# A change to a kernel

A Trainium2 kernel in raw Bass. Each change is traced through the code before it is run; then its result is given, and at the end why.

## The inputs

From the reference program:

~~~python
kernel_name = 'mk_audio_tower_d4_tok_aud1d256_r4_574c9d'
~~~

The reference program's inputs, by name, type and shape:

~~~text
x: float32 [64, 4000]
L0_attn_Wq: float32 [64, 64]
L0_attn_bq: float32 [64]
L0_attn_Wk: float32 [64, 64]
L0_attn_bk: float32 [64]
L0_attn_Wv: float32 [64, 64]
L0_attn_bv: float32 [64]
L0_attn_Wo: float32 [64, 64]
L0_attn_bo: float32 [64]
L0_ffn_Wr: float32 [64, 8]
L0_ffn_br: float32 [8]
L0_ffn_W1: float32 [8, 64, 128]
L0_ffn_b1: float32 [8, 128]
L0_ffn_W2: float32 [8, 128, 64]
L0_ffn_b2: float32 [8, 64]
L0_ffn_gamma: float32 [64]
L0_ffn_beta: float32 [64]
L1_attn_W_Q: float32 [64, 64]
L1_attn_W_K: float32 [64, 64]
L1_attn_W_V: float32 [64, 64]
L1_ffn_ln1_w: float32 [64]
L1_ffn_ln2_w: float32 [64]
L1_ffn_wq: float32 [64, 64]
L1_ffn_wk: float32 [32, 64]
L1_ffn_wv: float32 [32, 64]
L1_ffn_wo: float32 [64, 64]
L1_ffn_router_w: float32 [8, 64]
L1_ffn_w1: float32 [8, 170, 64]
L1_ffn_w2: float32 [8, 64, 170]
L1_ffn_w3: float32 [8, 170, 64]
L2_attn_W_embed: float32 [3, 192, 64]
L2_attn_b_embed: float32 [3, 192]
L2_attn_W_out: float32 [64, 192]
L2_attn_b_out: float32 [64]
L2_ffn_attention_mask: float32 [8, 1, 1, 1024]
L2_ffn_wr: float32 [64, 1]
L2_ffn_br: float32 [1]
L2_ffn_w1: float32 [64, 256]
L2_ffn_b1: float32 [256]
L2_ffn_w2: float32 [256, 64]
L2_ffn_b2: float32 [64]
L3_attn_Wqkv: float32 [64, 1536]
L3_attn_Wout: float32 [512, 64]
L3_attn_bout: float32 [64]
L3_ffn_gate_w: float32 [64, 8]
L3_ffn_gate_b: float32 [8]
L3_ffn_w1: float32 [8, 64, 256]
L3_ffn_b1: float32 [8, 256]
L3_ffn_w2: float32 [8, 256, 64]
L3_ffn_b2: float32 [8, 64]
~~~

## The kernel

This version passes the check below. Parts that the changes do not touch are left out, as marked.

~~~python
import math
from contextlib import ExitStack
import numpy as np
import concourse.bass as bass
from concourse import mybir
F32 = mybir.dt.float32
BF16 = mybir.dt.bfloat16
ALU = mybir.AluOpType
ACT = mybir.ActivationFunctionType
AX = mybir.AxisListType
BATCH, SAMPLES = 64, 4000
C = 64
POINTS = 4 * (SAMPLES - 1) + 1
T = (POINTS - 64) // 64 + 1
PT = 125
OFF = T - PT
ROWS = (OFF, PT)
PAIRS = BATCH // 2
EXPERTS = 8
NEG = -1.0e30
# ... lines 21 to 26 stand in the diff
    "att0.loaded": 2,
    "att0.m_done": 2,
    "att0.max_ready": 8,
    "att0.mean_stored": 2,
    "att0.qm_ready": 2,
    "att0.s_done": 8,
# ... lines 33 to 44 left out
    "att1.s_done": 8,
    "att1.st_done": 8,
    "att1.stored": 2,
    "att1.vec": 4,
    "att2.const_loaded": 5,
# ... lines 50 to 67 stand in the diff
    "att3.scaled": 16,
    "att3.stored": 2,
    "att3.v0_ready": 2,
    "att3.v1_ready": 2,
    "att3.v_done": 2,
# ... lines 73 to 121 left out
class Event:
# ... lines 123 to 126 left out
        self.per = PER.get(self.key, 1)
# ... lines 128 to 130 left out
    def one(self):
        self.fired += 1
        return self.sem, self.unit
    def after(self, i, k=None):
        k = self.per - 1 if k is None else k
        return self.sem, (i * self.per + (self.per + k + 2)) * self.unit
    def before(self, i):
        return self.sem, (i * self.per + (self.per + 1)) * self.unit
    def lagging(self, i):
        return self.sem, (i * self.per + 1) * self.unit
    def latest(self, i):
        return self.after(i, (self.fired - 1) % self.per)
# ... lines 143 to 146 left out
        self.per = PER.get(self.key, 1)
        self.fired = 0
    def one(self, u):
        self.fired += 1
        return self.sems[u], 16
    def after(self, n, u):
        return self.sems[u], (n - u) * (8 * self.per) + 16 * self.per + self.start
    def lagging(self, n, u):
        return self.sems[u], (n - u) * (8 * self.per) + 16
class Stage:
# ... lines 157 to 162 left out
    def __exit__(self, *e):
# ... lines 164 to 168 left out
        sems = [x for s in self.events.values() for x in (s.sems if isinstance(s, TransferEvents) else [s.sem])]
# ... lines 170 to 172 left out
    def event(self, name, dma=False, bodies=1):
        s = self.events[name] = Event(self.nc, self.name, name, 16 if dma else 1)
        s.loops = bodies
        return s
    def transfers(self, name, bodies=BODIES, start=16):
# ... lines 178 to 180 left out
    def sb(self, name, shape, dt=F32):
        return self.ctx.enter_context(self.nc.sbuf_tensor(f"{self.name}_{name}", shape, dt))
    def held(self, engine):
        gate = self.gates.get(engine.engine)
        if gate is None:
            gate = self.gates[engine.engine] = self.nc.alloc_semaphore(
                name=f"{self.name}_held_{len(self.gates)}")
        engine.sem_inc(gate, 1)
# ... lines 189 to 204 left out
def load_pair(sp, tile, dram, i, width=C):
# ... lines 206 to 209 left out
def store_pair(sp, dram, tile, i, width=C):
# ... lines 211 to 214 left out
class Norm:
    def __init__(self, st, rows, groups, bodies=1, name="norm"):
# ... lines 217 to 222 left out
        self.expo = st.sb(name + "_exponent", [rows, groups])
# ... lines 224 to 227 left out
    def center(self, v, i, x, chain):
        v.reduce_sum(self.sum[:, :], x, AX.X).then_inc(*chain.one())
        v.wait_ge(*chain.latest(i))
        v.tensor_scalar(self.sum[:, :], self.sum[:, :], -1.0 / C, None, ALU.mult).then_inc(*chain.one())
        v.wait_ge(*chain.latest(i))
        v.tensor_tensor(self.xc[:, :, :], x, bc(self.sum[:, :], C), ALU.add).then_inc(*self.centered.one())
    def scale(self, v, i, k, x, out, eps, chain):
# ... lines 235 to 252 left out
def stage_tokenizer(nc, A, h):
# ... lines 254 to 262 left out
    with Stage(nc, "tok") as st:
# ... lines 264 to 276 left out
        bias = st.sb("bias", [128, 4])
        pI = st.psum("pI", [128, 2, 512])
        pM = st.psum("pM", [128, 2, 512])
        const_loaded = st.event("const_loaded", dma=True)
# ... lines 281 to 295 left out
        with st.block() as block:
# ... lines 297 to 353 left out
            def _(a):
                a.wait_ge(*memset_done.after(0))
                for s in range(SLOTS):
                    if s < GROUPS:
# ... lines 358 to 364 left out
                        a.activation(gauss[:, u, :], gauss[:, u, :], ACT.Exp, bias=bias[:, 2:3],
                                     scale=-0.5).then_inc(*kernels_done.one())
# ... lines 367 to 439 left out
def pipelined(engine, front, main, steps=None):
# ... lines 441 to 448 left out
class HalfNorm:
    def __init__(self, st, bodies, name="norm", rows=PT, groups=4, ways=1, about=True):
# ... lines 451 to 457 left out
        self.expo = st.sb(name + "_exponent", shape)
# ... lines 459 to 496 left out
    def scale(self, g, n, out, way=0):
# ... lines 498 to 500 left out
def waves(engine, parts, steps, period=2):
# ... lines 502 to 517 left out
def since(n, first):
    return not isinstance(n, int) or n >= first
def upto(n):
    return min(n, PAIRS - 1) if isinstance(n, int) else n
def streamed(sp, ahead, keep, store, lead=4):
# ... lines 523 to 539 left out
    def __init__(self, st, twice=False, tiles=2, rows=PT):
        self.st, self.twice = st, twice
        self.tiles = tiles
# ... lines 543 to 545 left out
        self.xT = st.sb("xT", [C + 1, 2, 2, T])
        self.H1 = st.sb("H1", [rows, 2, tiles, 2, C])
        self.ident = st.sb("ident", [128, 128])
        self.norm = Norm(st, rows, 2 * tiles, bodies=BODIES)
        self.pX = st.psum("pX", [C * (1 + twice), 2, 256])
        self.const_loaded = st.event("const_loaded", dma=True)
# ... lines 552 to 557 left out
        self.xT_ready = st.event("xT_ready", bodies=BODIES)
        self.h_ready = st.event("h_ready", bodies=BODIES)
# ... lines 560 to 563 left out
    def stream(self, sp, src, dst, beside=None, after=None):
# ... lines 565 to 611 left out
    def transpose(self, pe, n, u):
        pe.wait_ge(*self.xn_ready.after(n))
        pe.wait_ge(*self.xT_ready.before(n))
        self.st.held(pe)
        transpose_rows(pe, self.pX, self.xn[:, u, :, :, :], self.ident).then_inc(*self.xT_done.one())
# ... lines 617 to 621 left out
        ins = self.norm.scale(v, n, 0, self.norm.xc[:, :, :], g4(self.xn[:, u, :, :, 0:C]), 1e-5, self.front_vec)
# ... lines 623 to 635 left out
def const(sp, signal, dst, src):
    sp.dma_start(dst, src).then_inc(*signal.one())
# ... lines 638 to 647 left out
        self.earlier = st.sb("rank_earlier", [rows, EXPERTS * EXPERTS])
# ... lines 649 to 664 left out
def stage_attention0(nc, A, h, mean_dram):
    H, D = 4, 16
    DV = D + 1
    ROOM = 128 // H
    STEPS = 8
    WAVES = 8
    with Stage(nc, "att0") as st:
        norm = HalfNorm(st, bodies=WAVES)
# ... lines 673 to 677 left out
        ident = st.sb("ident", [128, 128])
        ident16 = st.sb("ident16", [128, 128], BF16)
# ... lines 680 to 682 left out
        wo = st.sb("wo", [2 * C, 2 * C])
        bqk = st.sb("bqk", [128, 2])
        bv = st.sb("bv", [PT, 2 * H * DV])
        bo = st.sb("bo", [PT, C])
        xT = st.sb("xT", [2 * C, 2, T])
        qT = st.sb("qT", [128, 2, 2, T])
        kT = st.sb("kT", [128, 2, 2, T])
        qmT = st.sb("qmT", [128, 2, T])
        V = st.sb("V", [PT, 2, 2, 2 * H, 32])
# ... lines 692 to 696 left out
        oT = st.sb("oT", [2 * C, T])
        mean = st.sb("mean", [2 * C, 2 * PAIRS])
        pX = st.psum("pX", [128, 512])
        pQ = st.psum("pQ", [128, 2, 512])
        pS = st.psum("pS", [PT, 4, 512])
        pO = st.psum("pO", [128, 512])
        const_loaded = st.event("const_loaded", dma=True)
# ... lines 704 to 1007 left out
        ident = st.sb("ident", [128, 128])
# ... lines 1009 to 1027 left out
        const_loaded = st.event("const_loaded", dma=True)
# ... lines 1029 to 1131 left out
def stage_ffn0(nc, A, h, extra, gates, chosen):
    E, F = EXPERTS, 128
    STEPS, PERIOD, WAVES = 4, 8, 16
    with Stage(nc, "ffn0") as st:
        norm = HalfNorm(st, bodies=WAVES)
# ... lines 1137 to 1139 left out
        ident = st.sb("ident", [128, 128])
# ... lines 1141 to 1145 left out
        xT = st.sb("xT", [2 * C, T])
        hT = st.sb("hT", [F, 2, 2, T])
        yT = st.sb("yT", [2 * C, T])
# ... lines 1149 to 1154 left out
        scaled = st.sb("scaled", [PT, 4, C])
# ... lines 1156 to 1160 left out
        const_loaded = st.event("const_loaded", dma=True)
        memset_done = st.event("memset_done")
        loaded = st.transfers("loaded", bodies=WAVES)
        weights = st.transfers("weights", bodies=WAVES)
# ... lines 1165 to 1389 left out
LOW = T + PT
def stage_retention1(nc, A, h):
    STEPS, WAVES, ROUNDS = 4, 4, 6
    with Stage(nc, "ret1") as st:
        norm = HalfNorm(st, bodies=WAVES)
# ... lines 1395 to 1398 left out
        ident = st.sb("ident", [128, 128])
# ... lines 1400 to 1402 left out
        xT = st.sb("xT", [2 * C, T])
        turn = st.sb("turn", [2 * C, 2, 2, T])
        qkT = st.sb("qkT", [2 * C, 2, T])
        V = st.sb("V", [PT, 2, 2, 2, C])
# ... lines 1407 to 1411 left out
        pO = st.psum("pO", [PT, 512])
        const_loaded = st.event("const_loaded", dma=True)
# ... lines 1414 to 1569 left out
def stage_attention1(nc, A, h, hx_dram, flatT_dram, mix_dram):
    H, D, KV = 4, 16, 2
# ... lines 1572 to 1574 left out
    STEPS, PERIOD, WAVES = 8, 4, 12
    with Stage(nc, "att1") as st:
        norm = HalfNorm(st, bodies=WAVES, ways=2)
# ... lines 1578 to 1583 left out
        ident = st.sb("ident", [128, 128])
        ident16 = st.sb("ident16", [128, 128], BF16)
        mask = st.sb("mask", [PT, 2, LOW])
        mask16 = st.sb("mask16", [PT, 2, LOW], BF16)
        wqk = st.sb("wqk", [2 * C, 4, 128])
        wv = st.sb("wv", [2 * C, 2 * KV * D])
        wo = st.sb("wo", [2 * C, 2 * C])
# ... lines 1591 to 1594 left out
        xT = st.sb("xT", [2 * C, 2, T])
        turn = st.sb("turn", [128, 2, 2, 2, T])
        qT = st.sb("qT", [128, 2, 2, T])
        kT = st.sb("kT", [128, PERIOD, 2, T])
        qmT = st.sb("qmT", [128, 2, T])
        V = st.sb("V", [PT, 2, 2, 2 * KV, 32])
# ... lines 1601 to 1604 left out
        of = st.sb("of", [PT, 4 * H, D])
        oT = st.sb("oT", [2 * C, T])
# ... lines 1607 to 1619 left out
        pQ = st.psum("pQ", [128, 2, 512])
        pS = st.psum("pS", [PT, 4, 512])
        pO = st.psum("pO", [128, 512])
        const_loaded = st.event("const_loaded", dma=True)
# ... lines 1624 to 2091 left out
        self.st = st
# ... lines 2093 to 2097 left out
    def split(self, e, n, u, x):
        top, low = slice(0, C), slice(C, 2 * C)
        hm, hl, rest = (y.rearrange("c (b t) -> c b t", b=2) for y in (self.hm[:, u, :], self.hl[:, u, :],
                                                                       self.rest[:, :]))
        def link(ins):
            ins.then_inc(*self.chain.one())
            e.wait_ge(*self.chain.latest(n))
            self.st.held(e)
        e.wait_ge(*self.ready.before(n))
        self.st.held(e)
        link(e.tensor_copy(hl, x))
        link(e.tensor_tensor(rest, x, hl, ALU.subtract))
        link(e.tensor_copy(hm[top], hl[top]))
        link(e.tensor_copy(hm[low], rest[low]))
        link(e.tensor_tensor(rest[low], rest[low], hm[low], ALU.subtract))
        e.tensor_copy(hl[low], rest[low]).then_inc(*self.ready.one())
# ... lines 2114 to 2126 left out
        ident = st.sb("ident", [128, 128])
# ... lines 2128 to 2131 left out
        yT = st.sb("yT", [2 * C, T])
# ... lines 2133 to 2135 left out
        const_loaded = st.event("const_loaded", dma=True)
# ... lines 2137 to 2143 left out
        y_done = st.event("y_done", bodies=BODIES)
        yT_ready = st.event("yT_ready", bodies=BODIES)
        turned = st.event("turned", bodies=BODIES)
        h_ready = st.event("h_ready", bodies=BODIES)
# ... lines 2148 to 2227 left out
                    def outputs(first):
                        if first == 0:
                            pe.wait_ge(*yT_ready.before(n))
                        pe.wait_ge(*hid_ready.after(n))
                        st.held(pe)
                        for k in range(first, first + NCH // 2):
                            for b in range(2):
                                ins = pe.matmul(pY[b * C:(b + 1) * C, 0:T], w2[:, k, :], hT[:, u, k, b, :],
                                                start=(k == 0), stop=(k == NCH - 1))
                        if first:
                            ins.then_inc(*y_done.one())
# ... lines 2239 to 2282 left out
def stage_attention2(nc, A, h):
    TH, HEADS, W = T // 3, 3, 192
    WC = W // 2
    SCALE = C ** -0.5
    STEPS, WAVES = 4, 6
    GR = 2 * HEADS
    EVEN = TH // 16 * 16
    with Stage(nc, "att2") as st:
        norm = HalfNorm(st, bodies=WAVES, rows=TH, groups=GR)
# ... lines 2292 to 2295 left out
        ident = st.sb("ident", [128, 128])
        we = st.sb("we", [WC, HEADS, 2, C])
        be = st.sb("be", [WC, HEADS, 2])
        wo = st.sb("wo", [WC, 2, C])
        bo = st.sb("bo", [TH, C])
# ... lines 2301 to 2303 left out
        bias = st.sb("bias", [TH, HEADS, 2, C])
        xT = st.sb("xT", [2 * C, 2, T])
        AT = st.sb("AT", [2 * C, 2, HEADS, TH])
        V = st.sb("V", [TH, 2, 2, HEADS * C])
# ... lines 2308 to 2310 left out
        PTr = st.sb("PTr", [TH, GR * TH])
# ... lines 2312 to 2318 left out
        pP = st.psum("pP", [TH, 512])
        pO = st.psum("pO", [TH, 512])
        const_loaded = st.event("const_loaded", dma=True)
        memset_done = st.event("memset_done")
        folded = st.event("folded")
        weights = st.event("weights")
# ... lines 2325 to 2339 left out
        with st.block() as block:
# ... lines 2341 to 2417 left out
            def _(pe):
                pe.wait_ge(*const_loaded.after(0))
                for hd in range(HEADS):
                    for b in range(2):
                        r = slice(b * C, (b + 1) * C)
                        at = slice(hd * C, (hd + 1) * C)
# ... lines 2424 to 2477 left out
                def ends(n, u, step):
# ... lines 2479 to 2485 left out
                    if step == 2:
# ... lines 2487 to 2490 left out
                        for b in range(2):
                            for hd in range(HEADS):
                                g = b * HEADS + hd
                                at = (2 * hd + b) * C
# ... lines 2495 to 2499 left out
            def _(a):
# ... lines 2501 to 2510 left out
                def soft(n, u, step):
                    if step == 1:
# ... lines 2513 to 2516 left out
                        for b in range(2):
                            for hd in range(HEADS):
                                g = b * HEADS + hd
                                ins = a.activation(P[:, u, g, :], pS[:, b, hd * TH:(hd + 1) * TH], ACT.Exp,
                                                   bias=nb[:, g:g + 1], accum_out=den[:, u, hd, b:b + 1])
# ... lines 2522 to 2575 left out
def stage_depths2(nc, A, h):
    F, KEEP = 256, int(0.5 * T) - 1
    STEPS, WAVES, ROUNDS = 4, 4, 6
    with Stage(nc, "mod2") as st:
        norm = HalfNorm(st, bodies=WAVES)
# ... lines 2581 to 2584 left out
        ident = st.sb("ident", [128, 128])
# ... lines 2586 to 2592 left out
        xT = st.sb("xT", [2 * C, T])
# ... lines 2594 to 2599 left out
        yT = st.sb("yT", [2 * C, T])
# ... lines 2601 to 2608 left out
        const_loaded = st.event("const_loaded", dma=True)
# ... lines 2610 to 2618 left out
        with st.block() as block:
# ... lines 2620 to 2651 left out
            def _(g):
                g.wait_ge(*memset_done.after(0))
                def pre(n, u, step):
# ... lines 2655 to 2660 left out
                    if step == 3:
# ... lines 2662 to 2664 left out
                        norm.scale(g, n, g4(xn[:, u, :, :, :])).then_inc(*xn_ready.one())
# ... lines 2666 to 2681 left out
            def _(pe):
# ... lines 2683 to 2709 left out
                def main(n, u, step):
# ... lines 2711 to 2720 left out
                    if step == 1:
                        pe.wait_ge(*hid_ready.after(n))
                        pe.wait_ge(*yT_ready.before(n))
# ... lines 2724 to 2728 left out
                        ins.then_inc(*y_done.one())
                    if step == 2:
                        pe.wait_ge(*yT_ready.after(n))
# ... lines 2732 to 2735 left out
                        ins.then_inc(*turned.one())
                waves(pe, (lambda n, u, step: None, proj, main), STEPS)
            @block.scalar
            def _(a):
                a.wait_ge(*const_loaded.after(0))
                def proj(n, u, step):
                    if step == 0:
                        a.wait_ge(*xT_done.after(n))
                        a.wait_ge(*hid_done.before(n))
                        a.activation(xT[:, :], pX[:, 0:T], ACT.Copy).then_inc(*xT_ready.one())
                    if step == 1:
# ... lines 2747 to 2750 left out
                        a.activation(W[:, u, :, :], pW[:, :, 0:T], ACT.Identity, bias=br[:, 0:1]).then_inc(
                            *w_ready.one())
                        a.wait_ge(*hid_done.after(n))
                        if since(n, 2):
                            a.wait_ge(*y_done.after(n - 2))
                        for k in range(2):
                            ins = a.activation(hT[:, u, k, :, :], pH[:, :, k * T:(k + 1) * T], ACT.Gelu_apprx_tanh,
                                               bias=b1[:, k:k + 1])
                        ins.then_inc(*hid_ready.one())
                def main(n, u, step):
                    if step == 1:
                        a.wait_ge(*y_done.after(n))
                        a.wait_ge(*turned.before(n))
                        a.activation(yT[:, :], pY[:, 0:T], ACT.Identity, bias=b2[:, 0:1]).then_inc(*yT_ready.one())
                waves(a, (lambda n, u, step: None, proj, main), STEPS)
            @block.vector
            def _(v):
                v.memset(norm.expo[:, :], -0.5).then_inc(*memset_done.one())
# ... lines 2769 to 2776 left out
                def main(n, u, step):
# ... lines 2778 to 2792 left out
                    if step == 3:
# ... lines 2794 to 2799 left out
                        v.wait_ge(*turned.after(n))
# ... lines 2801 to 2804 left out
def stage_attention3(nc, A, h):
    H, D, KNN = 8, 64, 32
    HP = H // 2
    STEPS, PLACES = 2 * HP, 6
    WAVES = 6
    SCALE = D ** -0.5
    TAKEN = -3.0e38
    with Stage(nc, "att3") as st:
        norm = HalfNorm(st, bodies=WAVES)
        F = st.sb("F", [PT, 2, 2, 2, C])
        X = st.sb("X", [PT, 2, 2, 2, C])
        xn = st.sb("xn", [PT, 2, 2, C])
# ... lines 2817 to 2824 stand in the diff
        xT = st.sb("xT", [2 * C, 2, T])
        sqT = st.sb("sqT", [2 * C, T])
        near = st.sb("near", [PT, 2, 2, T])
# ... lines 2828 to 2870 stand in the diff
                    st.held(sp)
                    for ins in load_pair(sp, F[:, u, :, :, :], h, n):
# ... lines 2873 to 2887 left out
            def _(g):
                g.wait_ge(*memset_done.after(0))
                def pre(n, u, x):
                    s, place = divmod(x, PLACES)
                    if place == 5:
# ... lines 2893 to 2899 left out
                        if s == 5:
                            g.wait_ge(*xT_done.before(n))
                            norm.scale(g, n, g4(xn[:, :, :, :])).then_inc(*xn_ready.one())
                    if s == 7 and place == 1:
                        g.wait_ge(*xT_ready.after(n))
                        g.wait_ge(*d_done.before(n))
                        g.tensor_tensor(sqT[:, :], xT[:, u, :], xT[:, u, :], ALU.mult).then_inc(*sq_ready.one())
                def scale(n, j, c):
                    own = P[:, j % 2, c, :, :]
                    g.wait_ge(*rden_ready.after(n, 2 * j + c))
                    g.tensor_tensor(own, own, bc(rden[:, j % 2, c, :], T), ALU.mult).then_inc(*scaled.one())
                def main(n, u, x):
                    s, place = divmod(x, PLACES)
                    if place in (0, 3) and s >= 1:
                        scale(n, s - 1, place // 3)
                def post(n, u, x):
                    s, place = divmod(x, PLACES)
                    if place in (0, 3) and s == 0:
                        scale(n, STEPS - 1, place // 3)
                waves(g, (pre, nothing, main, post), STEPS * PLACES)
# ... lines 2920 to 2933 stand in the diff
                                               xn[0:ROWS[t], t, :, :].rearrange("p b c -> p (b c)"),
                                               ident[0:ROWS[t], 0:ROWS[t]])
# ... lines 2936 to 2942 stand in the diff
                                r = slice(b * C, (b + 1) * C)
                                pe.matmul(pQ[0:PT, b, t * T:(t + 1) * T], xT[r, u, t * OFF:t * OFF + PT], xT[r, u, :],
                                          start=True, stop=False)
                            for b in range(2):
                                r = slice(b * C, (b + 1) * C)
                                ins = pe.matmul(pQ[0:PT, b, t * T:(t + 1) * T], half[r, :], sqT[r, :], start=False,
                                                stop=True)
# ... lines 2950 to 2973 stand in the diff
                        pe.wait_ge(*qk_ready.after(n, s))
# ... lines 2975 to 2989 stand in the diff
                        pe.matmul(pS[:, 2 * (s % 2) + c, 0:2 * T], ident16[0:PT, 0:PT],
                                  mask16[:, u, b, :, :].rearrange("p t n -> p (t n)"), start=True, stop=True)
                    for t in range(2):
# ... lines 2993 to 2999 stand in the diff
                def turn(n, j, c):
                    pe.wait_ge(*scaled.after(n, 2 * j + c))
                    pe.wait_ge(*pt_ready.after(n, 2 * j + c - 1))
                    st.held(pe)
                    for t in range(2):
                        for kt in range(2):
                            ins = pe.transpose(pP[0:PT, kt * T + t * OFF:kt * T + t * OFF + ROWS[t]],
                                               P[0:ROWS[t], j % 2, c, t, kt * OFF:kt * OFF + PT],
                                               ident[0:ROWS[t], 0:ROWS[t]])
                    ins.then_inc(*pt_done.one())
# ... lines 3010 to 3016 stand in the diff
                    st.held(pe)
# ... lines 3018 to 3027 stand in the diff
                    if place == 1:
                        scores(n, u, s)
# ... lines 3030 to 3033 left out
                def post(n, u, x):
                    s, place = divmod(x, PLACES)
                    if place in (0, 3) and s < 2:
# ... lines 3037 to 3064 stand in the diff
                        a.wait_ge(*xT_done.after(n))
# ... lines 3066 to 3075 stand in the diff
                        a.wait_ge(*v_done.after(n, s - 2))
                        a.activation(V[:, u, s - 2, 0, :], pQ[0:PT, 0, :], ACT.Copy).then_inc(*v0_ready.one())
                def exps(n, j, c):
                    r = j % 2
                    a.wait_ge(*max_ready.after(n, 2 * j + c))
                    a.wait_ge(*pt_done.after(n, 2 * (j - 2) + c))
                    for t in range(2):
                        ins = a.activation(P[:, r, c, t, :], pS[:, 2 * r + c, t * T:(t + 1) * T], ACT.Exp,
                                           bias=nb[:, r, c, t:t + 1], accum_out=den[:, r, c, t:t + 1])
                    ins.then_inc(*exp_ready.one())
                def evict(n, j, c):
# ... lines 3087 to 3115 stand in the diff
                        return
                    if s == 0:
                        v.wait_ge(*loaded.after(n, u))
# ... lines 3119 to 3139 left out
                def proj(n, u, x):
# ... lines 3141 to 3143 left out
                    if place == 5 and s in (2, 3):
                        if since(n, 2):
                            v.wait_ge(*o_done.after(n - 2))
                        v.wait_ge(*v_done.after(n, s - 2))
                        v.tensor_copy(V[:, u, s - 2, 1, :], pQ[0:PT, 1, :]).then_inc(*v1_ready.one())
                    if place == 5 and s == 7:
                        if since(n, 2):
                            v.wait_ge(*s_done.after(n - 2))
# ... lines 3152 to 3154 left out
                def invert(n, j, c):
                    r = j % 2
                    v.wait_ge(*exp_ready.after(n, 2 * j + c))
                    v.wait_ge(*scaled.after(n, 2 * (j - 2) + c))
                    v.reciprocal(rden[:, r, c, :], den[:, r, c, :]).then_inc(*rden_ready.one())
                def main(n, u, x):
                    s, place = divmod(x, PLACES)
                    if place in (2, 3):
                        c = place - 2
                        v.wait_ge(*s_done.after(n, 2 * s + c))
                        v.wait_ge(*exp_ready.after(n, 2 * (s - 2) + c))
                        v.tensor_reduce(nb[:, s % 2, c, :], pS[:, 2 * (s % 2) + c, 0:2 * T].rearrange(
# ... lines 3167 to 3183 stand in the diff
                        v.wait_ge(*stored.lagging(n, u))
                        v.tensor_tensor(H1[:, u, :, :, :].rearrange("p t b c -> p (t b c)"), pQ[0:PT, 1, 0:256],
                                        X[:, u, :, :, :].rearrange("p t b c -> p (t b c)"), ALU.add).then_inc(
                            *h_ready.one())
                waves(v, (pre, proj, main, post), STEPS * PLACES)
def stage_switch3(nc, A, h, mix_dram, out):
# ... lines 3190 to 3193 left out
    STEPS, PLACES, PERIOD = E, 5, 4
    WAVES, ROUNDS = 8, 12
    with Stage(nc, "sw3") as st:
        norm = HalfNorm(st, bodies=WAVES)
# ... lines 3198 to 3201 left out
        ident = st.sb("ident", [128, 128])
# ... lines 3203 to 3208 left out
        one = st.sb("one", [1, PT])
        first = st.sb("first", [PT, E])
        upto_f = st.sb("upto", [PT, PT])
# ... lines 3212 to 3214 left out
        xT = st.sb("xT", [2 * C, PERIOD, T])
# ... lines 3216 to 3234 left out
        const_loaded = st.event("const_loaded", dma=True)
# ... lines 3236 to 3249 left out
        with st.block() as block:
# ... lines 3251 to 3322 left out
            def _(g):
                g.wait_ge(*memset_done.after(0))
                def pre(n, u, x):
                    s, place = divmod(x, PLACES)
                    if place == 3:
# ... lines 3328 to 3334 left out
                        if s == 6:
                            g.wait_ge(*xT_done.before(n))
                            norm.scale(g, n, g4(xn[:, :, :, :])).then_inc(*xn_ready.one())
# ... lines 3338 to 3352 left out
            def _(pe):
                pe.wait_ge(*const_loaded.after(0))
                pe.wait_ge(*memset_done.after(0))
                def gate(n, u, x):
# ... lines 3357 to 3368 left out
                    if s == 1:
                        pe.wait_ge(*xT_ready.after(n))
                        st.held(pe)
                        for t in range(2):
                            at = slice(t * 2 * E, (t + 1) * 2 * E)
# ... lines 3374 to 3376 left out
                    if s == 4:
# ... lines 3378 to 3385 left out
                        both, b0, b1 = slice(0, 2 * E), slice(0, E), slice(E, 2 * E)
# ... lines 3387 to 3406 left out
                def outputs(n, e):
                    pe.wait_ge(*hid_ready.after(n, 2 * e + 1))
                    pe.wait_ge(*z_ready.after(n, e - 2))
                    st.held(pe)
                    for k in (2 * e, 2 * e + 1):
                        for b in range(2):
                            ins = pe.matmul(pY[b * C:(b + 1) * C, e % 2, 0:T], w2[:, k, :], hT[:, k % 4, b, :],
                                            start=(k % 2 == 0), stop=(k % 2 == 1))
                    ins.then_inc(*y_done.one())
# ... lines 3416 to 3470 left out
            def _(v):
# ... lines 3472 to 3542 left out
                def post(n, u, x):
# ... lines 3544 to 3563 left out
                    if place == 4 and s == 4:
                        v.wait_ge(*turned.after(n))
# ... lines 3566 to 3594 left out
def interpolation_taps():
# ... lines 3596 to 3611 left out
    both = np.zeros((36, (T + 1) // 2, 2, 64), f)
# ... lines 3613 to 3671 left out
def kernel(**inputs):
# ... lines 3673 to 3677 left out
    given = {k: _np.asarray(v) for k, v in inputs.items()}
    x = given.pop("x")
    arrays = dict(constants())
    turned = _np.concatenate([x[:, :1], x[:, :1], x], axis=1).T
    arrays["x_turned"] = _np.concatenate([turned, _np.zeros_like(turned[0:2])], axis=0)
    for name, a in given.items():
# ... lines 3684 to 3687 left out
        if name == "L0_ffn_W1":
            each = _np.concatenate([_np.concatenate([a, a], axis=1), given["L0_ffn_W2"]], axis=2)
            both = _np.zeros((8, 8, 128, 384), _np.float32)
# ... lines 3691 to 3702 left out
        if name == "L2_ffn_wr":
            arrays["wr_wide"] = _np.broadcast_to(a, (64, PT))
        if name == "L2_ffn_br":
            arrays["mod2_br"] = a.reshape(1)
        if name == "L2_ffn_b1":
            arrays["mod2_b1"] = a.reshape(2, 128).T
# ... lines 3709 to 3715 stand in the diff
    arrays["att0_wv"] = diagonal(per_head(given["L0_attn_Wv"].T, 4, 17))
    arrays["att0_wo"] = diagonal(given["L0_attn_Wo"].T)
    arrays["att0_bqk"] = _np.stack([per_head(given["L0_attn_bq"], 4), per_head(given["L0_attn_bk"], 4, 32, 1.0)], 1)
    arrays["att0_bv"] = _np.tile(per_head(given["L0_attn_bv"], 4, 17, 1.0), 2)
# ... lines 3720 to 3724 left out
            wide.append(twice(per_head(rows.reshape(64, 64).T, 4)))
    arrays["att1_wqk"] = _np.concatenate(wide, 1)
    arrays["att1_wv"] = diagonal(given["L1_ffn_wv"].T)
# ... lines 3728 to 3733 stand in the diff
        turns += [given[name], given[name].reshape(64, 32, 2)[:, :, ::-1].reshape(64, 64)]
    arrays["ret1_w"] = _np.concatenate([diagonal(a) for a in turns + [given["L1_attn_W_V"]]], 1)
    arrays["sw3_wg"] = diagonal(given["L3_ffn_gate_w"])
    arrays["sw3_bg"] = _np.tile(given["L3_ffn_gate_b"], 2)
    arrays["sw3_b2"] = twice(given["L3_ffn_b2"].T)
    arrays["att1_ones"] = (_np.arange(128) % 32 == 16).astype(_np.float32)[:, None]
    arrays = {f"in_{k}": _np.ascontiguousarray(a) for k, a in arrays.items()}
    A = {k[3:]: nc.dram_tensor(k, a.shape, _mybir.dt.from_np(a.dtype), kind="ExternalInput").ap()
         for k, a in arrays.items()}
# ... lines 3743 to 3746 left out
~~~

## The check

Each version is built for the chip and then run in the instruction-level simulator with its race detector on. The run must end, and the outputs must be finite and agree with the reference within bounds. A version can fail by a data race, a semaphore race, a deadlock, NaN or inf, wrong values, a read of memory that it has not written, or a refusal by the build. The simulator fills memory that was never written with NaN and refuses most reads of bytes that still belong to an earlier tile.

## Change 1, to the kernel above

~~~diff
--- before.py
+++ after.py
@@ -21,6 +21,10 @@
 BODIES = 4
 TRANSPOSED = ("L2_attn_W_out",)
 PER = {
+    "att3.const_loaded": 5,
+    "att3.yT_ready": 2,
+    "att3.qk_ready": 5,
+    "att3.qk_done": 5,
     "att0.const_loaded": 8,
     "att0.exp_ready": 8,
     "att0.kept": 2,
@@ -50,18 +54,14 @@
     "att2.kept": 6,
     "att2.loaded": 6,
     "att2.stored": 6,
-    "att3.const_loaded": 7,
     "att3.exp_ready": 16,
     "att3.kept": 2,
     "att3.loaded": 2,
     "att3.max_ready": 16,
     "att3.near_ready": 2,
-    "att3.oT_ready": 8,
     "att3.o_done": 8,
     "att3.pt_done": 16,
     "att3.pt_ready": 16,
-    "att3.qk_done": 8,
-    "att3.qk_ready": 8,
     "att3.rden_ready": 16,
     "att3.rounds": 16,
     "att3.s_done": 16,
@@ -2817,8 +2817,12 @@
         H1 = st.sb("H1", [PT, 2, 2, 2, C])
         ident = st.sb("ident", [128, 128])
         ident16 = st.sb("ident16", [128, 128], BF16)
-        w = st.sb("w", [2 * C, 3 * H * D])
+        wT = st.sb("wT", [128, 3, HP, C])
         wo = st.sb("wo", [128, HP, C])
+        wqk = st.sb("wqk", [2 * C, H * C])
+        wvo = st.sb("wvo", [2 * C, H * C])
+        both = st.sb("both", [2 * C, 2 * C])
+        fold = st.sb("fold", [2 * C, C])
         bo = st.sb("bo", [2 * C, 1])
         diag = st.sb("diag", [PT, 2, T])
         half = st.sb("half", [2 * C, PT])
@@ -2828,43 +2832,43 @@
         top8 = st.sb("top8", [PT, 2, 2, 8])
         mask16 = st.sb("mask16", [PT, 2, 2, 2, T], BF16)
         qT = st.sb("qT", [128, 2, HP, 2, T])
-        kT = st.sb("kT", [128, 2, HP, 2, T])
+        kT = st.sb("kT", [128, 2, 2, T])
         V = st.sb("V", [PT, 2, 2, 2, H * D])
         nb = st.sb("nb", [PT, 2, 2, 2])
         P = st.sb("P", [PT, 2, 2, 2, T])
         den = st.sb("den", [PT, 2, 2, 2])
         rden = st.sb("rden", [PT, 2, 2, 2])
         PTr = st.sb("PTr", [PT, 2, 2, 2 * T])
-        oT = st.sb("oT", [128, 2, HP, 2, T])
-        yT = st.sb("yT", [2 * C, T])
+        yT = st.sb("yT", [2 * C, 2, T])
         pQ = st.psum("pQ", [128, 2, 512])
         pS = st.psum("pS", [PT, 4, 512])
         pP = st.psum("pP", [128, 512])
         pO = st.psum("pO", [128, 512])
         const_loaded = st.event("const_loaded", dma=True)
         memset_done = st.event("memset_done")
+        folded = st.event("folded")
+        weights = st.event("weights")
         loaded = st.transfers("loaded", bodies=WAVES)
         kept = st.transfers("kept", bodies=WAVES)
         stored = st.transfers("stored", bodies=WAVES)
         names = """xn_ready xT_done xT_ready sq_ready d_done near_ready rounds mask_ready qk_done qk_ready v_done
-            v0_ready v1_ready s_done max_ready exp_ready rden_ready scaled pt_done pt_ready o_done oT_ready y_done
-            yT_ready turned h_ready"""
+            v0_ready v1_ready s_done max_ready exp_ready rden_ready scaled pt_done pt_ready o_done yT_ready turned
+            h_ready"""
         (xn_ready, xT_done, xT_ready, sq_ready, d_done, near_ready, rounds, mask_ready, qk_done, qk_ready, v_done,
-         v0_ready, v1_ready, s_done, max_ready, exp_ready, rden_ready, scaled, pt_done, pt_ready, o_done, oT_ready,
-         y_done, yT_ready, turned, h_ready) = (st.event(x, bodies=WAVES) for x in names.split())
+         v0_ready, v1_ready, s_done, max_ready, exp_ready, rden_ready, scaled, pt_done, pt_ready, o_done, yT_ready,
+         turned, h_ready) = (st.event(x, bodies=WAVES) for x in names.split())
         def nothing(n, u, x):
             pass
-        def latest(event, n, k):
-            return event.after(n, k) if not isinstance(n, int) or n < PAIRS else event.after(PAIRS - 1)
+        def latest(event, n):
+            return event.after(upto(n))
         with st.block() as block:
             @block.sync
             def _(sp):
                 cl = const_loaded
                 const(sp, cl, ident[:, :], A["const_ident"])
-                for b in range(2):
-                    const(sp, cl, w[b * C:(b + 1) * C, :], A["L3_attn_Wqkv"])
-                    const(sp, cl, bo[b * C:(b + 1) * C, :], A["L3_attn_bout"].rearrange("(c o) -> c o", o=1))
                 const(sp, cl, wo[:, :, :], A["L3_attn_Wout"].rearrange("(k n) c -> n k c", k=HP))
+                const(sp, cl, wT[:, :, :, :], A["att3_WT"].rearrange("(p k n) c -> n p k c", p=3, k=HP))
+                const(sp, cl, bo[0:C, :], A["L3_attn_bout"].rearrange("(c o) -> c o", o=1))
                 const(sp, cl, diag[:, :, :], A["const_self"])
                 def ahead(n, u):
                     sp.wait_ge(*norm.centered.lagging(n))
@@ -2920,14 +2924,24 @@
             @block.tensor
             def _(pe):
                 pe.wait_ge(*const_loaded.after(0))
+                for hp in range(HP):
+                    for c in range(2):
+                        r = slice(c * D, (c + 1) * D)
+                        at = slice(hp * 128 + c * C, hp * 128 + (c + 1) * C)
+                        for b in range(2):
+                            o = slice(b * C, (b + 1) * C)
+                            pe.matmul(pQ[o, 0, at], wT[r, 0, hp, :], wT[r, 1, hp, :], start=True, stop=True)
+                            ins = pe.matmul(pQ[o, 1, at], wT[r, 2, hp, :], wo[r, hp, :], start=True, stop=True)
+                ins.then_inc(*folded.one())
                 pe.wait_ge(*memset_done.after(0))
+                pe.wait_ge(*weights.after(0))
                 def pre(n, u, x):
                     s, place = divmod(x, PLACES)
                     if place != 5:
                         return
                     if s == 6:
                         pe.wait_ge(*xn_ready.after(n))
-                        pe.wait_ge(*qk_ready.after(n - 1, 6))
+                        pe.wait_ge(*qk_ready.after(n - 1))
                         st.held(pe)
                         for t in range(2):
                             ins = pe.transpose(pQ[:, 0, t * OFF:t * OFF + ROWS[t]],
@@ -2936,7 +2950,8 @@
                         ins.then_inc(*xT_done.one())
                     if s == 7:
                         pe.wait_ge(*sq_ready.after(n))
-                        pe.wait_ge(*qk_ready.after(n - 1, 7))
+                        if since(n, 3):
+                            pe.wait_ge(*h_ready.after(n - 3))
                         st.held(pe)
                         for t in range(2):
                             for b in range(2):
@@ -2950,24 +2965,19 @@
                         ins.then_inc(*d_done.one())
                 def proj(n, u, x):
                     s, place = divmod(x, PLACES)
-                    if place == 2:
+                    if place == 2 and s < 5:
                         if s == 0:
                             pe.wait_ge(*near_ready.after(n))
-                        elif s in (3, 4):
+                        elif s >= 3:
                             pe.wait_ge(*v0_ready.after(n, s - 3))
                             pe.wait_ge(*v1_ready.after(n, s - 3))
-                        elif s == 5 and since(n, 2):
-                            pe.wait_ge(*yT_ready.after(n - 2))
-                        elif s == 6 and since(n, 2):
-                            pe.wait_ge(*h_ready.after(n - 2))
-                        elif s == 7:
-                            pe.wait_ge(*latest(xT_ready, n + 1, 0))
-                        pe.wait_ge(*qk_ready.after(n, s - 1))
-                        st.held(pe)
-                        at = (s % 2) * H * D + (s // 2) * 128
+                        if s:
+                            pe.wait_ge(*qk_ready.after(n, s - 1))
+                        st.held(pe)
                         for b in range(2):
                             r = slice(b * C, (b + 1) * C)
-                            ins = pe.matmul(pQ[:, b, 0:T], w[r, at:at + 128], xT[r, u, :], start=True, stop=True)
+                            ins = pe.matmul(pQ[:, b, 0:T], wqk[r, s * 128:(s + 1) * 128] if s < HP else both[r, :],
+                                            xT[r, u, :], start=True, stop=True)
                         ins.then_inc(*qk_done.one())
                     if place == 5 and s in (2, 3):
                         t = s - 2
@@ -2975,15 +2985,14 @@
                         st.held(pe)
                         for b in range(2):
                             r = slice(b * C, (b + 1) * C)
-                            ins = pe.matmul(pQ[0:PT, b, :], xT[r, u, t * OFF:t * OFF + PT], w[r, 2 * H * D:3 * H * D],
+                            ins = pe.matmul(pQ[0:PT, b, :], xT[r, u, t * OFF:t * OFF + PT], wvo[r, :],
                                             start=True, stop=True)
                         ins.then_inc(*v_done.one())
                 def scores(n, u, s):
                     b, hp = divmod(s, HP)
                     if s == 0:
                         pe.wait_ge(*mask_ready.after(n))
-                    if s < HP:
-                        pe.wait_ge(*qk_ready.after(n, 2 * hp + 1))
+                        pe.wait_ge(*qk_ready.after(n))
                     pe.wait_ge(*exp_ready.after(n, 2 * (s - 2) + 1))
                     st.held(pe)
                     for c in range(2):
@@ -2993,7 +3002,7 @@
                         for c in range(2):
                             r = slice(c * D, (c + 1) * D)
                             ins = pe.matmul(pS[:, 2 * (s % 2) + c, t * T:(t + 1) * T],
-                                            qT[r, u, hp, b, t * OFF:t * OFF + PT], kT[r, u, hp, b, :], start=False,
+                                            qT[r, u, hp, b, t * OFF:t * OFF + PT], kT[r, u, b, :], start=False,
                                             stop=True, tile_position=(c * D, 0), skip_group_check=True)
                             if t:
                                 ins.then_inc(*s_done.one())
@@ -3010,7 +3019,8 @@
                 def values(n, u, j):
                     b, hp = divmod(j, HP)
                     pe.wait_ge(*pt_ready.after(n, 2 * j + 1))
-                    pe.wait_ge(*oT_ready.after(n, j - 1))
+                    if hp == 0:
+                        pe.wait_ge(*yT_ready.after(n - 1, b))
                     if j == 0:
                         pe.wait_ge(*v0_ready.after(n))
                         pe.wait_ge(*v1_ready.after(n))
@@ -3018,10 +3028,10 @@
                     for kt in range(2):
                         for c in range(2):
                             hd = 2 * hp + c
-                            ins = pe.matmul(pO[c * D:(c + 1) * D, 0:T],
-                                            V[0:ROWS[kt], u, kt, b, hd * D:(hd + 1) * D],
-                                            PTr[0:ROWS[kt], j % 2, c, kt * T:(kt + 1) * T], start=(kt == 0),
-                                            stop=(kt == 1))
+                            ins = pe.matmul(pO[c * C:(c + 1) * C, b * T:(b + 1) * T],
+                                            V[0:ROWS[kt], u, kt, b, hd * C:(hd + 1) * C],
+                                            PTr[0:ROWS[kt], j % 2, c, kt * T:(kt + 1) * T],
+                                            start=(j % HP == 0 and kt == 0), stop=(hp == HP - 1 and kt == 1))
                     ins.then_inc(*o_done.one())
                 def main(n, u, x):
                     s, place = divmod(x, PLACES)
@@ -3037,28 +3047,20 @@
                         turn(n, s + STEPS - 2, place // 3)
                     if place == 4 and s < 3:
                         values(n, u, s + STEPS - 3)
-                    if place == 5 and s == 4:
-                        pe.wait_ge(*oT_ready.after(n))
-                        pe.wait_ge(*latest(qk_ready, n + 2, 4))
-                        pe.wait_ge(*h_ready.before(n))
-                        st.held(pe)
-                        for hp in range(HP):
-                            for b in range(2):
-                                ins = pe.matmul(pQ[b * C:(b + 1) * C, 0, 0:T], wo[:, hp, :], oT[:, u, hp, b, :],
-                                                start=(hp == 0), stop=(hp == HP - 1))
-                        ins.then_inc(*y_done.one())
                     if place == 5 and s == 5:
                         pe.wait_ge(*yT_ready.after(n))
-                        pe.wait_ge(*latest(qk_ready, n + 2, 5))
+                        pe.wait_ge(*latest(qk_ready, n + 2))
                         st.held(pe)
                         for t in range(2):
-                            ins = pe.transpose(pQ[0:PT, 1, t * 128:(t + 1) * 128], yT[:, t * OFF:t * OFF + PT],
-                                               ident[:, :])
+                            for b in range(2):
+                                ins = pe.matmul(pQ[0:PT, 1, t * 128 + b * C:t * 128 + (b + 1) * C],
+                                                yT[:, b, t * OFF:t * OFF + PT], fold[:, :], start=True, stop=True)
                         ins.then_inc(*turned.one())
                 waves(pe, (pre, proj, main, post), STEPS * PLACES)
             @block.scalar
             def _(a):
                 a.wait_ge(*const_loaded.after(0))
+                a.wait_ge(*weights.after(0))
                 def pre(n, u, x):
                     s, place = divmod(x, PLACES)
                     if place == 5 and s == 6:
@@ -3066,10 +3068,10 @@
                         a.activation(xT[:, u, :], pQ[:, 0, 0:T], ACT.Copy).then_inc(*xT_ready.one())
                 def proj(n, u, x):
                     s, place = divmod(x, PLACES)
-                    if place == 3:
+                    if place == 3 and s < 5:
                         a.wait_ge(*qk_done.after(n, s))
-                        a.activation((kT if s % 2 else qT)[:, u, s // 2, :, :], pQ[:, :, 0:T], ACT.Copy,
-                                     scale=1.0 if s % 2 else SCALE).then_inc(*qk_ready.one())
+                        a.activation(qT[:, u, s, :, :] if s < HP else kT[:, u, :, :], pQ[:, :, 0:T],
+                                     ACT.Copy).then_inc(*qk_ready.one())
                     if place == 5 and s in (2, 3):
                         if since(n, 2):
                             a.wait_ge(*o_done.after(n - 2))
@@ -3087,29 +3089,45 @@
                     a.wait_ge(*pt_done.after(n, 2 * j + c))
                     a.wait_ge(*o_done.after(n, j - 2))
                     a.activation(PTr[:, j % 2, c, :], pP[0:PT, 0:2 * T], ACT.Copy).then_inc(*pt_ready.one())
+                def outputs(n, b):
+                    a.wait_ge(*o_done.after(n, (b + 1) * HP - 1))
+                    a.wait_ge(*turned.before(n))
+                    a.activation(yT[:, b, :], pO[:, b * T:(b + 1) * T], ACT.Identity, bias=bo[:, 0:1]).then_inc(
+                        *yT_ready.one())
                 def main(n, u, x):
                     s, place = divmod(x, PLACES)
                     if place in (0, 2) and s >= 1:
                         exps(n, s - 1, place // 2)
                     if place in (1, 4) and s >= 2:
                         evict(n, s - 2, place // 4)
+                    if place == 5 and s == 6:
+                        outputs(n, 0)
                 def post(n, u, x):
                     s, place = divmod(x, PLACES)
                     if place in (0, 2) and s == 0:
                         exps(n, STEPS - 1, place // 2)
                     if place in (1, 4) and s < 2:
                         evict(n, s + STEPS - 2, place // 4)
-                    if place == 5 and s == 4:
-                        a.wait_ge(*y_done.after(n))
-                        a.activation(yT[:, :], pQ[:, 0, 0:T], ACT.Identity, bias=bo[:, 0:1]).then_inc(*yT_ready.one())
+                    if place == 5 and s == 2:
+                        outputs(n, 1)
                 waves(a, (pre, proj, main, post), STEPS * PLACES)
             @block.vector
             def _(v):
                 v.memset(half[:, :], -0.5)
-                v.memset(norm.expo[:, :], -0.5)
+                v.memset(bo[C:2 * C, :], 0.0)
+                v.memset(norm.expo[:, :], -0.5).then_inc(*memset_done.one())
+                v.wait_ge(*memset_done.after(0))
                 v.wait_ge(*const_loaded.after(0))
-                v.tensor_copy(ident16[:, :], ident[:, :]).then_inc(*memset_done.one())
-                v.wait_ge(*memset_done.after(0))
+                v.tensor_copy(ident16[:, :], ident[:, :])
+                for b in range(2):
+                    r = slice(b * C, (b + 1) * C)
+                    v.tensor_copy(fold[r, :], ident[r, r])
+                    for c in range(2):
+                        v.tensor_copy(both[r, c * C:(c + 1) * C], ident[r, r])
+                v.wait_ge(*folded.after(0))
+                v.tensor_scalar(wqk[:, :], pQ[:, 0, :], SCALE, None, ALU.mult)
+                v.tensor_copy(wvo[:, :], pQ[:, 1, :]).then_inc(*weights.one())
+                v.wait_ge(*weights.after(0))
                 def pre(n, u, x):
                     s, place = divmod(x, PLACES)
                     if place != 5:
@@ -3167,17 +3185,10 @@
                             "p (t n) -> p t n", t=2), AX.X, ALU.max, negate=True).then_inc(*max_ready.one())
                     if place in (0, 3) and s >= 1:
                         invert(n, s - 1, place // 3)
-                    if place == 5 and s >= 3:
-                        keep_values(n, u, s - 3)
-                def keep_values(n, u, j):
-                    v.wait_ge(*o_done.after(n, j))
-                    v.tensor_copy(oT[:, u, j % HP, j // HP, :], pO[:, 0:T]).then_inc(*oT_ready.one())
                 def post(n, u, x):
                     s, place = divmod(x, PLACES)
                     if place in (0, 3) and s == 0:
                         invert(n, STEPS - 1, place // 3)
-                    if place == 5 and s < 3:
-                        keep_values(n, u, s + STEPS - 3)
                     if place == 0 and s == 6:
                         v.wait_ge(*turned.after(n))
                         v.wait_ge(*kept.after(n, u))
@@ -3709,7 +3720,7 @@
         if name == "L2_ffn_b2":
             arrays["mod2_b2"] = twice(a[:, None])
     for name in ("L1_attn_W_Q", "L1_attn_W_K", "L1_attn_W_V", "L1_ffn_wq", "L1_ffn_wk", "L1_ffn_wv", "L1_ffn_wo", "L1_ffn_router_w", "L1_ffn_ln1_w", "L1_ffn_ln2_w", "L0_attn_Wq", "L0_attn_Wk", "L0_attn_Wv", "L0_attn_Wo", "L0_attn_bq", "L0_attn_bk", "L0_attn_bv", "L0_ffn_W1", "L0_ffn_W2", "L0_ffn_b1", "L1_ffn_w1", "L1_ffn_w2", "L1_ffn_w3", "L2_attn_b_embed", "L2_ffn_attention_mask",
-                 "L2_ffn_wr", "L2_ffn_br", "L2_ffn_b1", "L2_ffn_b2", "L3_ffn_w1", "L3_ffn_b1", "L3_ffn_b2", "L3_ffn_gate_w", "L3_ffn_gate_b"):
+                 "L2_ffn_wr", "L2_ffn_br", "L2_ffn_b1", "L2_ffn_b2", "L3_attn_Wqkv", "L3_ffn_w1", "L3_ffn_b1", "L3_ffn_b2", "L3_ffn_gate_w", "L3_ffn_gate_b"):
         del arrays[name]
     arrays["att0_wq"] = twice(per_head(given["L0_attn_Wq"].T, 4))
     arrays["att0_wk"] = twice(per_head(given["L0_attn_Wk"].T, 4))
@@ -3728,6 +3739,7 @@
     arrays["att1_wo"] = diagonal(given["L1_ffn_wo"].T)
     arrays["att1_wr"] = diagonal(given["L1_ffn_router_w"].T)
     arrays["att1_ln"] = _np.stack([_np.tile(given["L1_ffn_ln1_w"], 2), _np.tile(given["L1_ffn_ln2_w"], 2)], 1)
+    arrays["att3_WT"] = given["L3_attn_Wqkv"].T
     arrays["att2_be"] = given["L2_attn_b_embed"].reshape(6, 96).T
     turns = []
     for name in ("L1_attn_W_Q", "L1_attn_W_K"):
~~~

### Trace

1. The diff, hunk by hunk.
- `PER`: `att3.const_loaded` 7→5, `qk_ready` and `qk_done` 8→5, `yT_ready` 2, `oT_ready` gone.
- SBUF: `w` and `oT` go; `wT`, `wqk`, `wvo`, `both`, `fold` come; `kT` loses its head axis; `yT` becomes [128, 2, T].
- Events: `folded` and `weights` added, `oT_ready` and `y_done` removed.
- Sync: loads `ident`, `wo`, `wT`, `bo[0:C]`, `diag`.
- PE prologue: 32 matmuls into `pQ` banks 0 and 1.
- PE `pre` and `proj`: new waits, five projection steps, `wqk`, `both`, `wvo`.
- PE `scores`: one `qk_ready` wait, `kT[r, u, b, :]`.
- PE `values`: output `pO[c*C:(c+1)*C, b*T:(b+1)*T]`, new start and stop flags.
- PE `post`: output projection removed, fold matmuls into `pQ[0:PT, 1, ...]`.
- ScalarE: `outputs` reads `pO` into `yT`.
- VectorE: builds `fold`, `both`, `wqk`, `wvo`; `keep_values` removed.
- Host: `att3_WT` is the transposed `Wqkv`.

2. Counts. POINTS = 15997, T = 15933 // 64 + 1 = 249, OFF = 124, ROWS = (124, 125). The sync block has five `const` calls, matching 5. `qk_done` and `qk_ready` fire for s = 0..4, matching 5. `outputs` runs twice a pair, matching 2. `after(i, k)` is i·per + per + k + 2, so negative k rolls into the previous pair and `after(-1)` is per + 1. The initial value is set in lines left out.

3. SBUF space, per partition. Removed: `w` 6144, `kT` 15936, `oT` 15936, `yT` 996 bytes. Added: `wT` 3072, `wqk` 2048, `wvo` 2048, `both` 512, `fold` 256, `kT` 3984, `yT` 1992. The total shrinks by about 25 KB.

4. Algebra. `wT[n, p, k, c]` is Wqkv[c, p·512 + k·128 + n]. `matmul(wT[r,0,hp], wT[r,1,hp])` gives Wq_h·Wk_hᵀ, 64×64, at columns hp·128 + c·64, on both partition halves `o`. A projection with `wqk[r, s*128:...]` puts head 2s on rows 0..63 and head 2s+1 on rows 64..127. `both[r, :]` copies xT onto both halves as `kT`. SCALE enters once, in `tensor_scalar(wqk, ...)`. `values` sums even heads on partitions 0..63 and odd heads on 64..127; `fold` adds the halves; `bo[C:2*C]` is zero, so the bias enters once. The mathematics matches. `pO` columns reach 2·249 = 498, inside 512.

5. The PE prologue: do two row tiles share a bank? The operands are `wT[r, ...]` with `r = slice(c * D, (c + 1) * D)`, so c = 0 is row tile 0 and c = 1 is row tile 64. Run hp = 0:
- c=0, b=0: bank 0 then bank 1, partitions 0..63, columns 0..63, rows 0..63.
- c=0, b=1: bank 0 then bank 1, partitions 64..127, columns 0..63, rows 0..63.
- c=1, b=0: bank 0 then bank 1, partitions 0..63, columns 64..127, rows 64..127.
- c=1, b=1: the same on partitions 64..127.
Matmul 1 (row tile 0) and matmul 5 (row tile 64) write `pQ` bank 0, quadrants 0 and 1. No `wait_ge` and no `st.held` stands between them; the only increment is `folded` after the last matmul. The four tiles (0,0), (0,64), (64,0), (64,64) are distinct parts of the array. The Trainium skill, TensorE: Matmul & The Clock Gate, says matmuls on distinct tiles run concurrently, starting a few ns apart; in-order start and end therefore does not keep them from overlapping. The Trainium skill, PSUM — Partial Sum Buffer, says different row tiles may not access one bank at the same time, that software has to synchronize them, and that two such writes of one tiling mode into one bank × quadrant raise a collision with four or more columns. These have 64. The printed row-tiled matmuls elsewhere avoid this by construction: `pQ[0:PT, b, ...]` and `pQ[:, b, 0:T]` with `r` from b, and `pS[:, 2 * (s % 2) + c, ...]` with `r` from c, give each row tile its own bank. The prologue picks the bank by weight kind instead. This is an unsynchronized bank conflict, present for every hp, before the first pair.

6. Prologue readers. VectorE waits `folded.after(0)` before reading both banks; PE and ScalarE wait `weights.after(0)`. All 512 columns and 128 partitions of both banks are written. `fold`, `both` and `ident16` are written ahead of the `weights` increment in VectorE's in-order queue, and `bo[C:]` ahead of `memset_done`, which VectorE itself waits on. `ident[r, r]` and `fold[r, :]` start on the same partition. No unwritten read appears.

7. Accumulation in `pO`. `start` is true for j = 0 and j = 4 at kt = 0, for both c. c = 0 clears quadrants 0 and 1, c = 1 clears quadrants 2 and 3. The b = 0 group ends at j = 3 before j = 4 clears the bits, and clearing leaves data. At j = 0 of the next pair the b = 1 group has ended. The sums are right.

8. Does ScalarE read `pO` while PE writes it? `pO` is [128, 512] fp32, one bank. `outputs(n, 0)` waits `o_done.after(n, 3)` and reads columns 0..248. `values(n, 4)` writes columns 249..497 of the same bank on all partitions. Its waits are `pt_ready.after(n, 9)` and `yT_ready.after(n - 1, 1)`; the second covers only the previous pair. In ScalarE's `main`, s = 6 runs `evict(4, 0)` at place 1, `evict(4, 1)` at place 4, and `outputs(n, 0)` at place 5. So pt_ready index 9 fires just before the read, and releases `values(n, 4)`. The old wait `oT_ready.after(n, j - 1)`, which kept PE off the bank until the previous read ended, was removed. Nothing orders the read against the write. Addresses are disjoint, but the collision unit is bank × quadrant.

9. The other boundary. `outputs(n, 1)` sits at `post` s = 2, place 5. `values(n+1, 0)` waits `yT_ready.after(n, 0)`, not index 1, and `pt_ready.after(n+1, 1)`, fired by `evict` at `main` s = 2, place 4, ahead of that read. The same conflict repeats on every pair.

10. Waits on `pQ`. The transpose at `pre` s = 6 writes bank 0 after `qk_ready.after(n - 1)`; the V copies precede `proj` s = 3 and 4 by `v0_ready` and `v1_ready`. The fold matmuls write bank 1 after `latest(qk_ready, n + 2)`; with PAIRS = 32, n = 30 and 31 clamp to pair 31. `pre` s = 7 waits `h_ready.after(n - 3)`, which frees bank 1, and `sq_ready` implies `xT_ready`, which frees bank 0. `proj` s = 0 waits `near_ready`. `yT` is rewritten only after `turned.before(n)`. Each event awaited in the waits above fires at an earlier step, so no cycle shows among them; the body of `waves` is left out.

11. Weighing. Counts, space, algebra and initialisation close. Two bank conflicts stay open: the row-tile writes into `pQ` in the prologue, met first, and the ScalarE read of `pO` beside PE's write at j = 4 of pair 0. Both are missing orderings in the printed code whatever the schedule. If they go unreported because the bytes are disjoint, the values would be right. The forecast is a PSUM bank conflict.

Verdict before the run: it fails with a data race (chance of passing: 10 in 100).

### Result

The version failed with a data race.

~~~text
PsumBankConflict: PSUM bank conflict (core 0): PE WRITE(att3_pQ) and the earlier PE WRITE(att3_pQ) both use PSUM bank 0, partitions 0-31, and nothing orders them: the earlier instruction is PE instruction #10667 and engine PE is only synchronized with PE instructions through #10666. PSUM collision: two Tensor Engine matmuls from different row tiles (stationary operands at SBUF partitions 0 and 64, tiling mode 64x64) write the same PSUM bank quadrant (partitions 0-63 and 0-63) without ordering. The PE array runs different row tiles of one tiling mode concurrently; on trn2 this is NRT error 1004 (PSUM_COLLISION) at 4 or more fp32 columns per matmul and silently wrong sums at 1-2 columns.
Prior Instruction I-15578 :  PE Matmult wait:S[att3_const_loaded]>=176 out=[dt.float32@att3_pQ_set:[[1024, 64], [1, 64]]] in=[dt.float32@att3_wT_set+256:[[768, 64], [1, 64]], dt.float32@att3_wT_set:[[768, 64], [1, 64]]] start_tensor_calc=True stop_tensor_calc=True tile_size=(64, 64) tile_position=(0, 0) 
Current Instruction I-15582 :  PE Matmult out=[dt.float32@att3_pQ_set+64:[[1024, 64], [1, 64]]] in=[dt.float32@att3_wT_set+49408:[[768, 64], [1, 64]], dt.float32@att3_wT_set+49152:[[768, 64], [1, 64]]] start_tensor_calc=True stop_tensor_calc=True tile_size=(64, 64) tile_position=(64, 0) 
~~~

## Trying a fix

Step 5 found it: I-15578 is `wT` row tile 0 and I-15582 row tile 64, both at hp = 0, b = 0, writing `pQ` bank 0 on partitions 0-63. Banks must follow `c`. Steps 8 and 9 name the unguarded `pO` reads, mended too.

~~~diff
--- before.py
+++ after.py
@@ -2928,9 +2928,10 @@
                     for c in range(2):
                         r = slice(c * D, (c + 1) * D)
-                        at = slice(hp * 128 + c * C, hp * 128 + (c + 1) * C)
+                        at = slice(hp * C, (hp + 1) * C)
+                        vo = slice((HP + hp) * C, (HP + hp + 1) * C)
                         for b in range(2):
                             o = slice(b * C, (b + 1) * C)
-                            pe.matmul(pQ[o, 0, at], wT[r, 0, hp, :], wT[r, 1, hp, :], start=True, stop=True)
-                            ins = pe.matmul(pQ[o, 1, at], wT[r, 2, hp, :], wo[r, hp, :], start=True, stop=True)
+                            pe.matmul(pQ[o, c, at], wT[r, 0, hp, :], wT[r, 1, hp, :], start=True, stop=True)
+                            ins = pe.matmul(pQ[o, c, vo], wT[r, 2, hp, :], wo[r, hp, :], start=True, stop=True)
                 ins.then_inc(*folded.one())
                 pe.wait_ge(*memset_done.after(0))
@@ -3021,5 +3022,5 @@
                     pe.wait_ge(*pt_ready.after(n, 2 * j + 1))
                     if hp == 0:
-                        pe.wait_ge(*yT_ready.after(n - 1, b))
+                        pe.wait_ge(*yT_ready.after(n, b - 1))
                     if j == 0:
                         pe.wait_ge(*v0_ready.after(n))
@@ -3126,6 +3127,10 @@
                         v.tensor_copy(both[r, c * C:(c + 1) * C], ident[r, r])
                 v.wait_ge(*folded.after(0))
-                v.tensor_scalar(wqk[:, :], pQ[:, 0, :], SCALE, None, ALU.mult)
-                v.tensor_copy(wvo[:, :], pQ[:, 1, :]).then_inc(*weights.one())
+                for c in range(2):
+                    v.tensor_scalar(wqk[:, :].rearrange("p (k c n) -> p k c n", k=HP, c=2)[:, :, c, :],
+                                    pQ[:, c, 0:HP * C].rearrange("p (k n) -> p k n", k=HP), SCALE, None, ALU.mult)
+                    ins = v.tensor_copy(wvo[:, :].rearrange("p (k c n) -> p k c n", k=HP, c=2)[:, :, c, :],
+                                        pQ[:, c, HP * C:2 * HP * C].rearrange("p (k n) -> p k n", k=HP))
+                ins.then_inc(*weights.one())
                 v.wait_ge(*weights.after(0))
                 def pre(n, u, x):
~~~

Each row tile now has its own `pQ` bank: 256 query-key and 256 value-output columns fill 512, and the strided copies restore head order 2·hp + c. `values` waits for index 0 of its own pair at j = 4, and index 1 of the previous pair at j = 0; both come from earlier steps, so no cycle shows. No event count or space total changes. The risks are the rearranged views and an ordering that the first conflict hid. Chance of passing: 80 in 100.

The patched version passed the check.

The run confirms that banks chosen by `c` remove the conflict; the patched version was not run on a chip. The patch cures the fault and keeps the folding. "Banks must follow `c`" is too strong: a wait between the row tiles would also do. "the unguarded `pO` reads" is likely false: `turn` waits on `pt_ready.after(n, 2 * j + c - 1)`. The new `yT_ready` wait, not tested alone, then likely repeats that order.

## Why change 1 failed

The rule, stated in the Trainium skill, PSUM — Partial Sum Buffer: different row tiles may not write one bank at the same time, and software must synchronize them. The message reports it for one bank and quadrant. Disjoint columns do not help. The prologue is new with the change; the other row-tiled matmuls of att3 (`pQ[0:PT, b, ...]`, `pQ[:, b, 0:T]`, `pS[:, 2 * (s % 2) + c, ...]`) already kept a bank per row tile.

On a chip. On trn2 such a collision at 64 columns raises error 1004, so a run on the chip would end with that error if the writes overlap (not run).

The trace in hindsight. The forecast was right, and step 5 decided it, naming matmuls 1 and 5 of hp = 0, the reported pair.

Step 8, "Nothing orders the read against the write", and step 9, "The same conflict repeats on every pair", looked only at the waits inside `values` and missed the printed wait in `turn`, `pe.wait_ge(*pt_ready.after(n, 2 * j + c - 1))`. The calls in PE's `main` are partly left out, as is the body of `waves`. By the pattern printed in `post` (`turn` at places 0 and 3, `values` at place 4), `turn(n, 5, 1)` likely precedes `values(n, 4)` and waits for index 10, which ScalarE's `evict(n, 5, 0)` fires at s = 7, after `outputs(n, 0)`. So index 9 alone likely does not release `values(n, 4)`. In the same way `turn(n + 1, 1, 1)` likely precedes `values(n + 1, 0)` and waits for index 2, fired at s = 3, after `outputs(n, 1)`.

Step 11's "missing orderings in the printed code whatever the schedule" therefore likely stands for one conflict, not two. The failing run stopped at the first conflict and the patched version carries a changed wait in `values`, so neither run tests `pO` as steps 8 and 9 read it. The pass agrees with the counts of step 2 and the algebra of step 4.

To carry over. When new matmuls take their operands from different SBUF partition halves (row tiles 0 and 64), list the PSUM bank and quadrant each one writes. Two row tiles of one tiling mode that write the same quadrant need separate banks, or a wait or an explicit drain between them, even at disjoint columns.
